# A change to a kernel

A Trainium2 kernel in raw Bass. Each change is traced through the code before it is run; then its result is given, and at the end why.

## The inputs

From the reference program:

~~~python
kernel_name = 'mk_seq_preln_d1_jaxref_r8_e2c8a8'
~~~

The reference program's inputs, by name, type and shape:

~~~text
L0_attn_x: float32 [8, 256, 128]
L0_attn_Wqkv: float32 [3072, 128]
L0_attn_bqkv: float32 [3072]
L0_attn_Wout: float32 [128, 1024]
L0_attn_bout: float32 [128]
L0_attn_rel_k_emb: float32 [129, 64]
L0_attn_rel_v_emb: float32 [129, 64]
L0_attn_alphas_raw: float32 [3, 16]
L0_ffn_base_w: float32 [128, 128]
L0_ffn_base_b: float32 [128]
L0_ffn_lora_A: float32 [128, 8]
L0_ffn_lora_B: float32 [8, 8, 128]
L0_ffn_router_w: float32 [8, 128]
L0_ffn_router_b: float32 [8]
~~~

## The kernel

This version passes the check below. Parts that the changes do not touch are left out, as marked.

~~~python
import numpy as np
import concourse.bass as bass
from concourse import mybir
from contextlib import ExitStack
def preln_attention_ffn(nc: bass.Bass, x_d, wqkv_d, bqkv_d, wout_d, bout_d, relk_d, relv_d, relvc_d, alphas_d,
                        wffn_d, bffn_d, lorab_d, out_d):
    f32, bf16 = mybir.dt.float32, mybir.dt.bfloat16
    ALU, ACT = mybir.AluOpType, mybir.ActivationFunctionType
    AX = mybir.AxisListType
    B, N, DIM = x_d.shape
    P = 128
    VOCAB, DH = relv_d.shape
    MAXREL = (VOCAB - 1) // 2
    NP = wqkv_d.shape[1] // (3 * P)
# ... lines 15 to 17 left out
    SCALE = DH ** -0.5
    E_ = 8
    R_ = lorab_d.shape[0] // E_
    SCALING = 16 / R_
    EPS = 1e-5
    T = N // P
    TILES = B * T
    PAIRS = B * NP
    HEADS = 2 * PAIRS
    LOW = -3.0e38
    STEEP = 2.0 ** 64
# ... lines 29 to 34 left out
    FFN = DIM + E_ + R_
# ... lines 36 to 39 left out
    with ctx:
        def sb(name, shape, dt=f32):
            return ctx.enter_context(nc.sbuf_tensor(name, shape, dt))
        def sem(name):
            return ctx.enter_context(nc.semaphore(name))
        ident = sb("ident", [P, P])
# ... lines 46 to 56 left out
        rcol = sb("rcol", [P, NP, T])
# ... lines 58 to 62 left out
        wffn = sb("wffn", [P, FFN])
        bffn = sb("bffn", [P, FFN])
        lorab = sb("lorab", [P, DIM])
        x_sb = sb("x_sb", [P, TILES, DIM])
        stats = sb("stats", [P, TILES, 6])
        mv = sb("mv", [P, TILES, 2])
        std = sb("std", [P, TILES])
        rstd = sb("rstd", [P, TILES])
# ... lines 71 to 74 left out
        v_sb = [sb(f"v_sb{i}", [P, T, P]) for i in range(2)]
# ... lines 76 to 85 left out
        a_sb = [sb(f"a_sb{i}", [P, T, N]) for i in range(3)]
        aT = [sb(f"aT{i}", [P, 2, T, N]) for i in range(4)]
        clip = [sb(f"clip{i}", [P, 2, T, MAXREL]) for i in range(2)]
        diag = [sb(f"diag{i}", [P, 2, T, P]) for i in range(2)]
        diagT = [sb(f"diagT{i}", [P, 2, T, P]) for i in range(2)]
        r1T = [sb(f"r1T{i}", [P, N]) for i in range(3)]
        r2T = [sb(f"r2T{i}", [P, N]) for i in range(2)]
        r3T = [sb(f"r3T{i}", [P, N]) for i in range(2)]
# ... lines 94 to 99 stand in the diff
        ginv = sb("ginv", [P, TILES])
        gbf = sb("gbf", [P, TILES, E_], bf16)
        z_sb = sb("z_sb", [P, TILES, E_, R_])
        zT = sb("zT", [P, B, P])
        def pb(name):
            return ctx.enter_context(nc.psum_tensor(name, [P, 512], f32))
        ps_qk, ps_p0, ps_p1, ps_s0, ps_s1, ps_a, ps_d, ps_y = (
# ... lines 107 to 114 stand in the diff
        made, scratch_zero = sem("made"), sem("scratch_zero")
        relk_done, cols_done, relv_done = sem("relk_done"), sem("cols_done"), sem("relv_done")
        alpha_exp, alpha_done, wk_done, xb_done = sem("alpha_exp"), sem("alpha_done"), sem("wk_done"), sem("xb_done")
        dve_p, row_stats, var_done, std_done = sem("dve_p"), sem("row_stats"), sem("var_done"), sem("std_done")
        xn_done, xnT_ready, xnT_saved = sem("xn_done"), sem("xnT_ready"), sem("xnT_saved")
        qk_ready, qk_saved, q0_ready = sem("qk_ready"), sem("qk_saved"), sem("q0_ready")
        p_ready, band_saved, band_filled = sem("p_ready"), sem("band_saved"), sem("band_filled")
        band_out = [sem(f"band_out{i}") for i in range(4)]
        skew_in = [sem(f"skew_in{i}") for i in range(4)]
        s_ready, s_saved, s_added = sem("s_ready"), sem("s_saved"), sem("s_added")
        top_step, nmax_done = sem("top_step"), sem("nmax_done")
        limit_done, ramp_done, pen_added = sem("limit_done"), sem("ramp_done"), sem("pen_added")
        exp_done, rinv_done, normed = sem("exp_done"), sem("rinv_done"), sem("normed")
        diag_out = [sem(f"diag_out{i}") for i in range(DRING)]
        diag_in = [sem(f"diag_in{i}") for i in range(DRING)]
        t_ready, t_saved = sem("t_ready"), sem("t_saved")
        g_ready, g_saved, clipped = sem("g_ready"), sem("g_saved"), sem("clipped")
        v_ready, v_saved = sem("v_ready"), sem("v_saved")
        r1_ready, r2_ready, r3_ready = sem("r1_ready"), sem("r2_ready"), sem("r3_ready")
        r1_saved, r2_saved, r3_saved = sem("r1_saved"), sem("r2_saved"), sem("r3_saved")
        rows_ready, rows_saved = sem("rows_ready"), sem("rows_saved")
        proj_done, y_done, y_stats = sem("proj_done"), sem("y_done"), sem("y_stats")
        std2_done, yn_done, ynT_ready, ynT_saved = sem("std2_done"), sem("yn_done"), sem("ynT_ready"), sem("ynT_saved")
        f_ready, f_saved = sem("f_ready"), sem("f_saved")
# ... lines 139 to 145 stand in the diff
            return 0 <= p < PAIRS
        def past(p):
            return min(p + 1, PAIRS)
        def reach(eng, semaphore, value):
            if value > 0:
                eng.wait_ge(semaphore, value)
        def ring(eng, semaphores, i):
# ... lines 153 to 159 stand in the diff
            for g in range(GROUPS):
                sp.dma_start(x_sb[:, 4 * g:4 * g + 4, :], x_d[2 * g:2 * g + 2].rearrange("b (t p) d -> p (b t) d", p=P)
                             ).then_inc(x_in[g], 16)
                if g == 0:
                    sp.dma_start(wqkv[:, 0:2, :], wqkv_d[:, 0:2 * 3 * P].rearrange("p (h c) -> p h c", h=2)).then_inc(w_in, 16)
            sp.dma_start(wqkv[:, 2:NP, :], wqkv_d[:, 2 * 3 * P:].rearrange("p (h c) -> p h c", h=NP - 2)).then_inc(w_in2, 16)
            sp.wait_ge(made, MADE)
            for i in range(2):
                dst = bass.AP(band_d[i].tensor, DYN, [[2 * ROW, P], [ROW, 2], [1, P]])
                sp.dma_start(dst, zeros[:, 0:2 * P].rearrange("p (h c) -> p h c", h=2)).then_inc(scratch_zero, 16)
# ... lines 170 to 201 left out
            def slot(q):
# ... lines 203 to 212 left out
                if on(q + 2):
                    p = q + 2
                    for h in range(2):
                        sp.wait_ge(band_filled, p + 1)
                        ring(sp, skew_in, 2 * p + h - 4)
                        dst = bass.AP(band_d[p % 2].tensor, h * ROW, [[2 * ROW, P], [DYN + P, T], [1, DYN]])
                        sp.dma_start(dst, band[p % 2][:, h, :].rearrange("p (t c) -> p t c", t=T)
# ... lines 220 to 222 left out
                    fetch_diagonals(2 * q - 1)
            for q in SLOTS:
                slot(q)
                if q == -1:
# ... lines 227 to 237 stand in the diff
            nc.gpsimd.memset(zeros[:], 0.0).then_inc(made, 1)
            pool.wait_ge(made, 2)
            nc.gpsimd.affine_select(out=ident[:], in_=ones[:], compare_op=ALU.is_equal, fill=0.0, base=0,
                                    pattern=[[-1, P]], channel_multiplier=1).then_inc(made, 1)
            for h in range(2):
                nc.gpsimd.affine_select(out=mask[:, h, 0, :], in_=ones[:, 0:MAXREL], compare_op=ALU.is_ge, fill=0.0,
                                        base=-1, pattern=[[1, MAXREL]], channel_multiplier=-1).then_inc(made, 1)
                nc.gpsimd.affine_select(out=mask[:, h, 1, :], in_=ones[:, 0:MAXREL], compare_op=ALU.is_ge, fill=0.0,
                                        base=-1 - MAXREL, pattern=[[-1, MAXREL]], channel_multiplier=1).then_inc(made, 1)
# ... lines 247 to 252 stand in the diff
                pool.wait_ge(s_saved, g + 1)
                near = bass.AP(s_sb[g % 4][:].tensor, 0, [[T * N, P], [N + MAXREL, T], [1, WIN]])
                nc.gpsimd.tensor_tensor(near, near, skew[p % 2][:, g % 2, :, :], ALU.add).then_inc(s_added, 1)
            def negative_max(g):
                pool.wait_ge(top_step, 14 * g + 2)
                reach(pool, exp_done, T * (g - 1))
                nc.gpsimd.tensor_scalar(nmax[g % 2][:], top8[g % 2][:, :, 0], -1.0, 1.0, ALU.mult,
                                        ALU.mult).then_inc(nmax_done, 1)
            def scale_limit(g):
                pool.wait_ge(top_step, 14 * (g + 1))
                reach(pool, ramp_done, T * (g - 1))
                nc.gpsimd.tensor_scalar(limit[g % 2][:], top8[g % 2][:, :, TOPK - 1], STEEP, 1.0, ALU.mult,
                                        ALU.mult).then_inc(limit_done, 1)
# ... lines 266 to 270 left out
            def add_penalty(g):
                pool.wait_ge(ramp_done, T * (g + 1))
                nc.gpsimd.tensor_tensor(s_sb[g % 4][:], s_sb[g % 4][:], pen[g % 2][:], ALU.subtract).then_inc(pen_added, 1)
            def normalise(g):
                pool.wait_ge(rinv_done, g + 1)
                for t in range(T):
                    nc.gpsimd.tensor_scalar(a_sb[g % 3][:, t, :], a_sb[g % 3][:, t, :], rinv[g % 2][:, t:t + 1], 1.0,
                                            ALU.mult, ALU.mult).then_inc(normed, 1)
            def clip_block(p):
                pool.wait_ge(t_saved, 2 * p + 2)
                reach(pool, r1_ready, 2 * (p - 1))
                src = bass.AP(aT[p % 4][:].tensor, MAXREL, [[2 * T * N, P], [T * N, 2], [N + MAXREL, T], [1, MAXREL]])
                nc.gpsimd.tensor_tensor(clip[p % 2][:], src, mask[:], ALU.mult).then_inc(clipped, 1)
            def slot(q):
# ... lines 285 to 298 left out
                if on(q):
                    scale_limit(2 * q)
                    negative_max(2 * q + 1)
                    add_penalty(2 * q)
                if on(q + 1):
                    add_skew(2 * q + 2)
                if on(q):
                    normalise(2 * q)
            def scale_wout(i):
                pool.wait_ge(alpha_done, 1)
                pool.wait_ge(wout_in, 16 * 2)
                nc.gpsimd.tensor_tensor(wk[:, i, :, :], wout[:], al[:, :, i:i + 1].to_broadcast([P, NP, DIM]),
                                        ALU.mult).then_inc(wk_done, 1)
            def add_bout(g):
# ... lines 313 to 329 stand in the diff
                                        (bqkv[:], bqkv_d.rearrange("p (h c) -> p h c", h=NP), cols_in)):
                act.dma_start(dst, src).then_inc(semaphore, 16)
            act.wait_ge(var_done, 1)
            nc.scalar.activation(std[:, 0:4], mv[:, 0:4, 1], ACT.Sqrt).then_inc(std_done, 1)
            def save_xnT(g):
                act.wait_ge(xnT_ready, g + 1)
                nc.scalar.copy(xnT[:, g * 4 * P:(g + 1) * 4 * P], ps_y[:]).then_inc(xnT_saved, 1)
            def save_aT(g):
                p = g // 2
                act.wait_ge(t_ready, g + 1)
                reach(act, r3_ready, 2 * (p - 3))
                nc.scalar.copy(aT[p % 4][:, g % 2, :, :].rearrange("p c n -> p (c n)"), ps_a[:]).then_inc(t_saved, 1)
            def ramp(g):
                act.wait_ge(limit_done, g + 1)
                reach(act, pen_added, g - 1)
                for t in range(T):
                    nc.scalar.activation(pen[g % 2][:, t, :], s_sb[g % 4][:, t, :], ACT.Relu, bias=limit[g % 2][:, t:t + 1],
                                         scale=-STEEP).then_inc(ramp_done, 1)
            def exponent(g):
                act.wait_ge(pen_added, g + 1)
                act.wait_ge(nmax_done, g + 1)
                reach(act, t_ready, g - 2)
                ring(act, diag_out, g - 3)
                reach(act, rinv_done, g - 1)
                for t in range(T):
                    nc.scalar.activation(a_sb[g % 3][:, t, :], s_sb[g % 4][:, t, :], ACT.Exp, bias=nmax[g % 2][:, t:t + 1],
                                         scale=1.0, accum_out=rsum[g % 2][:, t:t + 1]).then_inc(exp_done, 1)
            def save_queries(p):
                hp = p % NP
# ... lines 359 to 363 left out
                nc.scalar.activation(q_sb[p % 3][:], ps_qk[:, 0:N], ACT.Identity, bias=bqkv[:, hp, 0:1],
                                     scale=1.0).then_inc(qk_saved, 1)
                if p == 0:
                    act.wait_ge(qk_ready, 1)
                ps_k = ps_a[:, 0:N] if p == 0 else ps_qk[:, N:2 * N]
                nc.scalar.activation(k_sb[p % 3][:], ps_k, ACT.Identity, bias=kcol[:, hp:hp + 1],
                                     scale=SCALE).then_inc(qk_saved, 1)
            def save_band(p):
                for h in range(2):
                    ring(act, band_out, 2 * p + h - 4)
                    act.wait_ge(p_ready, 2 * p + h + 1)
                    nc.scalar.copy(band[p % 2][:, h, FILL:FILL + 2 * P], ps_p[h][:, 0:2 * P]).then_inc(band_saved, 1)
            def save_scores(p):
                for h in range(2):
# ... lines 378 to 383 stand in the diff
                if on(q + 3):
                    save_queries(q + 3)
                if on(q + 2):
# ... lines 387 to 436 stand in the diff
            act.wait_ge(var_done, 2)
            nc.scalar.activation(std[:, 4:TILES], mv[:, 4:TILES, 1], ACT.Sqrt).then_inc(std_done, 1)
            for q in (-2, -1):
                save_band(q + 2)
                if on(q + 1):
                    save_scores(q + 1)
                save_queries(q + 3)
# ... lines 444 to 467 stand in the diff
            def own(ins):
                steps[0] += 1
                ins.then_inc(dve_p, 1)
                dve.wait_ge(dve_p, steps[0])
            def moments(a, e):
                for i in range(a, e):
                    if i % 4 == 0:
                        dve.wait_ge(x_in[i // 4], 16)
                    nc.vector.bn_stats(stats[:, i, :], x_sb[:, i, :]).then_inc(row_stats, 1)
                for i in range(a, e):
                    dve.wait_ge(row_stats, a + i + 1)
                    nc.vector.bn_aggr(mv[:, i, :], stats[:, i, :]).then_inc(row_stats, 1)
# ... lines 480 to 529 left out
            def add_projection(b):
                i = slice(T * b, T * (b + 1))
                dve.wait_ge(xb_done, GROUPS)
                dve.wait_ge(proj_done, NP * (b + 1))
                nc.vector.tensor_tensor(y_sb[:, i, :], ps_y[:, 0:T * DIM].rearrange("p (t c) -> p t c", t=T), y_sb[:, i, :],
                                        ALU.add).then_inc(y_done, 1)
            def row_moments(b):
                n = 2 * TILES + 2 * T * b
                dve.wait_ge(y_done, b + 1)
                for t in range(T):
                    nc.vector.bn_stats(stats[:, T * b + t, :], y_sb[:, T * b + t, :]).then_inc(row_stats, 1)
# ... lines 541 to 546 stand in the diff
                    dve.wait_ge(alpha_exp, 1)
# ... lines 548 to 597 stand in the diff
            def normal_columns(g):
                pe.wait_ge(xn_done, 4 * (g + 1))
                reach(pe, xnT_saved, g)
                for i in range(4):
                    last = transpose(ps_y[:, i * P:(i + 1) * P], xn[:, 4 * g + i, :], ident[:])
                last.then_inc(xnT_ready, 1)
            def attention_columns(g):
                pe.wait_ge(normed, T * (g + 1))
                reach(pe, t_saved, g)
                for c in range(T):
                    for t in range(T):
                        last = transpose(ps_a[:, c * N + t * P:c * N + (t + 1) * P],
                                         a_sb[g % 3][:, t, c * P:(c + 1) * P], ident[:])
                last.then_inc(t_ready, 1)
            def queries_and_keys(p):
                b, hp = divmod(p, NP)
# ... lines 614 to 626 left out
            def values(p):
                b, hp = divmod(p, NP)
                pe.wait_ge(qk_saved, 2 * past(p + 4))
                reach(pe, v_saved, p)
                for c in range(T):
                    last = mm(ps_v[:, c * P:(c + 1) * P], xnT[:, b * N + c * P:b * N + (c + 1) * P],
                              wqkv[:, hp, 2 * P:3 * P], start=True, stop=True)
                last.then_inc(v_ready, 1)
# ... lines 635 to 657 left out
            def diagonal_columns(p):
                for g in (2 * p, 2 * p + 1):
                    ring(pe, diag_in, g)
                reach(pe, rows_saved, p)
                for h in range(2):
                    for t in range(T):
                        last = transpose(ps_d[:, (h * T + t) * P:(h * T + t + 1) * P], diag[p % 2][:, h, t, :], ident[:])
                last.then_inc(g_ready, 1)
            def first_power(p):
                pe.wait_ge(v_saved, p + 1)
                pe.wait_ge(t_saved, 2 * p + 2)
                pe.wait_ge(g_saved, p + 1)
                pe.wait_ge(clipped, p + 1)
                for c in range(T):
                    for h in range(2):
                        d = slice(h * DH, (h + 1) * DH)
                        mm(ps_r1[d, 0:N], v_sb[p % 2][:, c, d], aT[p % 4][:, h, c, :], start=(c == 0), stop=False)
                for t in range(T):
                    for h in range(2):
                        d = slice(h * DH, (h + 1) * DH)
                        mm(ps_r1[d, t * P:(t + 1) * P], relv[:, t, :], diagT[p % 2][:, h, t, :], start=False, stop=False)
                for h in range(2):
                    d = slice(h * DH, (h + 1) * DH)
                    mm(ps_r1[d, MAXREL:MAXREL + P], clipv[:], clip[p % 2][:, h, :, :].rearrange("p t n -> p (t n)"),
                       start=False, stop=True).then_inc(r1_ready, 1)
            def next_power(ps, r, i, p, ready):
                for c in range(T):
                    for h in range(2):
                        d = slice(h * DH, (h + 1) * DH)
                        last = mm(ps[d, 0:N], r[:, i, c, d], aT[p % 4][:, h, c, :], start=(c == 0), stop=(c == T - 1))
                        if c == T - 1:
                            last.then_inc(ready, 1)
            def project(p):
                b, hp = divmod(p, NP)
                pe.wait_ge(wk_done, ORDER)
                pe.wait_ge(r1_saved, 2 * p + 2)
                pe.wait_ge(r2_saved, p + 1)
                if hp == 0:
                    reach(pe, y_done, b)
                for i, r in enumerate((r1T[p % 3], r2T[p % 2], r3T[p % 2])):
                    if i == 2:
                        pe.wait_ge(r3_saved, p + 1)
                    for t in range(T):
# ... lines 701 to 706 stand in the diff
                if on(q + 2):
                    relative_keys(q + 2)
                if on(q + 1):
                    scores(q + 1)
                if on(q - 1):
                    attention_columns(2 * q - 2)
# ... lines 713 to 729 stand in the diff
                    attention_columns(2 * q - 1)
# ... lines 731 to 745 stand in the diff
            for q in (-2, -1):
                relative_keys(q + 2)
                if on(q + 1):
# ... lines 749 to 795 stand in the diff
    import concourse.bacc as bacc
    from concourse.bass_utils import run_bass_kernel_spmd
    f = {k: np.asarray(v) for k, v in dict(
        x=L0_attn_x, wqkv=L0_attn_Wqkv, bqkv=L0_attn_bqkv, wout=L0_attn_Wout, bout=L0_attn_bout,
# ... lines 800 to 829 left out
~~~

## The check

Each version is built for the chip and then run in the instruction-level simulator with its race detector on. The run must end, and the outputs must be finite and agree with the reference within bounds. A version can fail by a data race, a semaphore race, a deadlock, NaN or inf, wrong values, a read of memory that it has not written, or a refusal by the build. The simulator fills memory that was never written with NaN and refuses most reads of bytes that still belong to an earlier tile.

## Change 1, to the kernel above

~~~diff
--- before.py
+++ after.py
@@ -94,6 +94,8 @@
         rows = [sb(f"rows{i}", [P, 2, T, P]) for i in range(2)]
         y_sb, yn, ynT, o_sb = x_sb, xn, xnT, xn
         ffn = sb("ffn", [P, TILES, FFN])
+        warm = sb("warm", [P, 1])
+        shift = sb("shift", [P, TILES])
         lmax = sb("lmax", [P, TILES])
         gate = sb("gate", [P, TILES, E_])
         gsum = sb("gsum", [P, TILES])
@@ -107,8 +109,10 @@
             pb(n) for n in ("ps_qk", "ps_p0", "ps_p1", "ps_s0", "ps_s1", "ps_a", "ps_d", "ps_y"))
         ps_p, ps_s = [ps_p0, ps_p1], [ps_s0, ps_s1]
         ps_v, ps_r1, ps_r2, ps_r3, ps_rows = ps_qk, ps_d, ps_p1, ps_p0, ps_d
-        ps_x, ps_f = [ps_s0, ps_s1], [ps_p0, ps_p1]
-        ps_l = [ps_qk, ps_a, ps_d, ps_y]
+        ps_x = [ps_s0, ps_s1, ps_s0, ps_s1, ps_qk]
+        ps_f = [ps_s0, ps_s1, ps_s0, ps_s1, ps_s0, ps_s1, ps_s0, ps_a]
+        ps_z = [ps_qk, ps_a, ps_d]
+        ps_l = [ps_s0, ps_s1, ps_qk, ps_a, ps_p0, ps_p1]
         x_in = [sem(f"x_in{g}") for g in range(TILES // 4)]
         relk_in, cols_in, w_in, w_in2, late_in, wout_in, ffn_in = (
             sem(n) for n in ("relk_in", "cols_in", "w_in", "w_in2", "late_in", "wout_in", "ffn_in"))
@@ -139,7 +143,7 @@
         lmax_done, gate_exp = sem("lmax_done"), sem("gate_exp")
         z_done, zT_ready, zT_saved = sem("z_done"), sem("zT_ready"), sem("zT_saved")
         l_ready, o_done = sem("l_ready"), sem("o_done")
-        by_done = sem("by_done")
+        by_done, warmed = sem("by_done"), sem("warmed")
         out_sent = sem("out_sent")
         block = ctx.enter_context(nc.Block())
         def on(p):
@@ -153,7 +157,8 @@
             if i >= 0:
                 eng.wait_ge(semaphores[i % len(semaphores)], 16 * (i // len(semaphores) + 1))
         SLOTS = range(-3, PAIRS + 4)
-        MADE = 1 + 1 + 1 + 4 + 1 + 1
+        MADE = 1 + 1 + 1 + 4 + 1 + 1 + 1
+        DONE = TILES - T
         GROUPS = TILES // 4
         @block.sync
         def _(sp):
@@ -227,11 +232,10 @@
                     load_wout()
                 if q == 2:
                     load_ffn()
-            for h in range(2):
-                sp.wait_ge(o_done, T * (h + 1))
-                sp.dma_start(out_d[h * B // 2:(h + 1) * B // 2].rearrange("b (t p) d -> p (b t) d", p=P),
-                             o_sb[:, h * TILES // 2:(h + 1) * TILES // 2, :]).then_inc(out_sent, 16)
-            sp.wait_ge(out_sent, 32)
+            for i, (a, e) in enumerate(((0, 4), (4, B - 1), (B - 1, B))):
+                sp.wait_ge(o_done, T * (i + 1))
+                sp.dma_start(out_d[a:e].rearrange("b (t p) d -> p (b t) d", p=P), o_sb[:, T * a:T * e, :]).then_inc(out_sent, 16)
+            sp.wait_ge(out_sent, 48)
         @block.gpsimd
         def _(pool):
             nc.gpsimd.memset(ones[:], 1.0).then_inc(made, 1)
@@ -247,6 +251,7 @@
             pool.wait_ge(made, 7)
             nc.gpsimd.tensor_scalar(mask[:, :, 1, :], mask[:, :, 1, :], -1.0, 1.0, ALU.mult, ALU.mult).then_inc(made, 1)
             nc.gpsimd.memset(bffn[:, DIM + E_:FFN], 0.0).then_inc(made, 1)
+            nc.gpsimd.memset(warm[:], 1.0).then_inc(made, 1)
             def add_skew(g):
                 p = g // 2
                 ring(pool, skew_in, g)
@@ -313,17 +318,42 @@
                 pool.wait_ge(xn_done, TILES)
                 nc.gpsimd.tensor_tensor(x_sb[:, 4 * g:4 * g + 4, :], x_sb[:, 4 * g:4 * g + 4, :],
                                         bout[:].unsqueeze(1).to_broadcast([P, 4, DIM]), ALU.add).then_inc(xb_done, 1)
-            for q in SLOTS:
+            def second_normal(a, e):
+                for i in range(a, e):
+                    nc.gpsimd.tensor_scalar(yn[:, i, :], y_sb[:, i, :], rstd[:, i:i + 1], shift[:, i:i + 1], ALU.mult,
+                                            ALU.add).then_inc(yn_done, 1)
+            def add_base(i, a, e):
+                pool.wait_ge(f_saved, e // T)
+                pool.wait_ge(y_done, e // T)
+                nc.gpsimd.tensor_tensor(y_sb[:, a:e, :], y_sb[:, a:e, :], ffn[:, a:e, 0:DIM], ALU.add).then_inc(by_done, 1)
+            for q in range(-3, PAIRS - 1):
                 slot(q)
                 if 1 <= q <= ORDER:
                     scale_wout(q - 1)
                 if ORDER < q <= ORDER + GROUPS:
                     add_bout(q - ORDER - 1)
-            for g in range(GROUPS):
-                pool.wait_ge(f_saved, 2 * g + 2)
-                pool.wait_ge(y_done, B)
-                nc.gpsimd.tensor_tensor(y_sb[:, 4 * g:4 * g + 4, :], y_sb[:, 4 * g:4 * g + 4, :],
-                                        ffn[:, 4 * g:4 * g + 4, 0:DIM], ALU.add).then_inc(by_done, 1)
+            q = PAIRS - 1
+            scale_limit(2 * q - 1)
+            clip_block(q - 2)
+            negative_max(2 * q)
+            add_penalty(2 * q - 1)
+            add_skew(2 * q + 1)
+            normalise(2 * q - 1)
+            scale_limit(2 * q)
+            negative_max(2 * q + 1)
+            add_penalty(2 * q)
+            pool.wait_ge(y_stats, 2)
+            second_normal(0, 4)
+            normalise(2 * q)
+            scale_limit(2 * q + 1)
+            clip_block(q - 1)
+            add_penalty(2 * q + 1)
+            second_normal(4, 8)
+            normalise(2 * q + 1)
+            second_normal(8, DONE)
+            clip_block(q)
+            for i, (a, e) in enumerate(((0, 4), (4, 8), (8, DONE), (DONE, TILES))):
+                add_base(i, a, e)
         @block.scalar
         def _(act):
             for dst, src, semaphore in ((relk[0:DH, :], relk_d, relk_in), (relk[DH:P, :], relk_d, relk_in),
@@ -378,6 +408,37 @@
                     act.wait_ge(s_ready, 2 * p + h + 1)
                     reach(act, exp_done, T * (2 * p + h - 3))
                     nc.scalar.copy(s_sb[(2 * p + h) % 4][:].rearrange("p t n -> p (t n)"), ps_s[h][:]).then_inc(s_saved, 1)
+            def save_diagonals(p):
+                act.wait_ge(g_ready, p + 1)
+                reach(act, r1_ready, 2 * (p - 1))
+                nc.scalar.copy(diagT[p % 2][:].rearrange("p h t n -> p (h t n)"), ps_d[:]).then_inc(g_saved, 1)
+            def save_values(p):
+                act.wait_ge(v_ready, p + 1)
+                reach(act, r1_ready, 2 * (p - 1))
+                nc.scalar.copy(v_sb[p % 2][:].rearrange("p t d -> p (t d)"), ps_v[:, 0:N]).then_inc(v_saved, 1)
+            def save_first(p):
+                hp = p % NP
+                act.wait_ge(r1_ready, 2 * p + 2)
+                reach(act, proj_done, p - 2)
+                for t in range(T):
+                    nc.scalar.activation(r1T[p % 3][:, t * P:(t + 1) * P], ps_r1[:, t * P:(t + 1) * P], ACT.Identity,
+                                         bias=rcol[:, hp, t:t + 1], scale=1.0).then_inc(r1_saved, 1)
+            def save_second(p):
+                act.wait_ge(r2_ready, 2 * p + 2)
+                reach(act, proj_done, p - 1)
+                nc.scalar.copy(r2T[p % 2][:], ps_r2[:, 0:N]).then_inc(r2_saved, 1)
+            def save_third(p):
+                act.wait_ge(r3_ready, 2 * p + 2)
+                reach(act, proj_done, p - 1)
+                nc.scalar.copy(r3T[p % 2][:], ps_r3[:, 0:N]).then_inc(r3_saved, 1)
+            def save_rows(q):
+                i = q - 2
+                a, e = (0 if on(q - 2) else 1), (2 if on(q - 3) else 1)
+                act.wait_ge(rows_ready, i + 1)
+                reach(act, r2_ready, 2 * (i - 1))
+                reach(act, r3_ready, 2 * (i - 2))
+                nc.scalar.copy(rows[i % 2][:, a:e, :, :].rearrange("p r t d -> p (r t d)"),
+                               ps_rows[:, a * N:e * N]).then_inc(rows_saved, 1)
             def slot(q):
                 if on(q - 1):
                     ramp(2 * q - 1)
@@ -387,50 +448,38 @@
                     save_band(q + 2)
                 if on(q - 1):
                     exponent(2 * q - 1)
-                if on(q - 1):
                     save_aT(2 * q - 2)
                 if on(q - 2):
-                    p = q - 2
-                    act.wait_ge(g_ready, p + 1)
-                    reach(act, r1_ready, 2 * (p - 1))
-                    nc.scalar.copy(diagT[p % 2][:].rearrange("p h t n -> p (h t n)"), ps_d[:]).then_inc(g_saved, 1)
+                    save_diagonals(q - 2)
                 if on(q + 1):
                     save_scores(q + 1)
                 if on(q):
                     ramp(2 * q)
                 if on(q - 3):
-                    p = q - 3
-                    act.wait_ge(r2_ready, 2 * p + 2)
-                    reach(act, proj_done, p - 1)
-                    nc.scalar.copy(r2T[p % 2][:], ps_r2[:, 0:N]).then_inc(r2_saved, 1)
+                    save_second(q - 3)
                 if on(q - 4):
-                    p = q - 4
-                    act.wait_ge(r3_ready, 2 * p + 2)
-                    reach(act, proj_done, p - 1)
-                    nc.scalar.copy(r3T[p % 2][:], ps_r3[:, 0:N]).then_inc(r3_saved, 1)
+                    save_third(q - 4)
                 if on(q - 2):
-                    p, hp = q - 2, (q - 2) % NP
-                    act.wait_ge(r1_ready, 2 * p + 2)
-                    reach(act, proj_done, p - 2)
-                    for t in range(T):
-                        nc.scalar.activation(r1T[p % 3][:, t * P:(t + 1) * P], ps_r1[:, t * P:(t + 1) * P], ACT.Identity,
-                                             bias=rcol[:, hp, t:t + 1], scale=1.0).then_inc(r1_saved, 1)
+                    save_first(q - 2)
                 if on(q):
                     exponent(2 * q)
                 if on(q - 1):
-                    p = q - 1
                     save_aT(2 * q - 1)
-                    act.wait_ge(v_ready, p + 1)
-                    reach(act, r1_ready, 2 * (p - 1))
-                    nc.scalar.copy(v_sb[p % 2][:].rearrange("p t d -> p (t d)"), ps_v[:, 0:N]).then_inc(v_saved, 1)
-                if on(q - 2) or on(q - 3):
-                    i = q - 2
-                    a, e = (0 if on(q - 2) else 1), (2 if on(q - 3) else 1)
-                    act.wait_ge(rows_ready, i + 1)
-                    reach(act, r2_ready, 2 * (i - 1))
-                    reach(act, r3_ready, 2 * (i - 2))
-                    nc.scalar.copy(rows[i % 2][:, a:e, :, :].rearrange("p r t d -> p (r t d)"),
-                                   ps_rows[:, a * N:e * N]).then_inc(rows_saved, 1)
+                    save_values(q - 1)
+                if on(q - 2):
+                    save_rows(q)
+            def root(a, e):
+                nc.scalar.activation(std[:, a:e], mv[:, a:e, 1], ACT.Sqrt).then_inc(std2_done, 1)
+            def save_ynT(g, a, e):
+                act.wait_ge(ynT_ready, g + 1)
+                nc.scalar.copy(ynT[:, a * P:e * P], ps_x[g][:, 0:(e - a) * P]).then_inc(ynT_saved, 1)
+            def gate_weights(i, a, e):
+                act.wait_ge(lmax_done, i + 1)
+                nc.scalar.activation(gate[:, a:e, :], gate[:, a:e, :], ACT.Exp).then_inc(gate_exp, 1)
+            def save_zT(i, a, e):
+                act.wait_ge(zT_ready, i + 1)
+                nc.scalar.mul(zT[:, a:e, :].rearrange("p b n -> p (b n)"), ps_z[i][:, 0:(e - a) * P],
+                              SCALING).then_inc(zT_saved, 1)
             save_xnT(0)
             act.wait_ge(cols_done, 1)
             save_queries(0)
@@ -444,24 +493,48 @@
             act.wait_ge(late_in, 16 * 8)
             nc.scalar.activation(al[:], al[:], ACT.Exp, scale=-1.0).then_inc(alpha_exp, 1)
             act.wait_ge(relv_done, 2 * T + 1)
-            for q in range(0, PAIRS + 4):
+            for q in range(0, PAIRS):
                 slot(q)
                 if 0 <= q < GROUPS - 1:
                     save_xnT(q + 1)
-            act.wait_ge(y_stats, 1)
-            nc.scalar.activation(std[:], mv[:, :, 1], ACT.Sqrt).then_inc(std2_done, 1)
-            for g in range(GROUPS):
-                act.wait_ge(ynT_ready, g + 1)
-                nc.scalar.copy(ynT[:, g * 4 * P:(g + 1) * 4 * P], ps_x[g % 2][:]).then_inc(ynT_saved, 1)
-            for h in range(2):
-                a = h * TILES // 2
-                act.wait_ge(lmax_done, h + 1)
-                nc.scalar.activation(gate[:, a:a + TILES // 2, :], gate[:, a:a + TILES // 2, :],
-                                     ACT.Exp).then_inc(gate_exp, 1)
-            for h in range(2):
-                act.wait_ge(zT_ready, h + 1)
-                nc.scalar.mul(zT[:, h * B // 2:(h + 1) * B // 2, :].rearrange("p b n -> p (b n)"), ps_x[h][:],
-                              SCALING).then_inc(zT_saved, 1)
+                if q == PAIRS - 2:
+                    act.wait_ge(y_stats, 1)
+                    root(0, DONE)
+            q = PAIRS
+            ramp(2 * q - 1)
+            save_aT(2 * q - 2)
+            save_diagonals(q - 2)
+            save_ynT(0, 0, 4)
+            save_ynT(1, 4, 8)
+            exponent(2 * q - 1)
+            save_second(q - 3)
+            save_third(q - 4)
+            save_first(q - 2)
+            save_ynT(2, 8, 12)
+            save_ynT(3, 12, DONE)
+            save_values(q - 1)
+            save_aT(2 * q - 1)
+            save_rows(q)
+            save_second(q - 2)
+            save_third(q - 3)
+            save_diagonals(q - 1)
+            save_first(q - 1)
+            save_rows(q + 1)
+            save_second(q - 1)
+            save_third(q - 2)
+            gate_weights(0, 0, DONE)
+            save_rows(q + 2)
+            nc.scalar.activation(warm[:, 0:1], warm[:, 0:1], ACT.Sqrt).then_inc(warmed, 1)
+            save_third(q - 1)
+            save_zT(0, 0, 4)
+            save_zT(1, 4, B - 1)
+            act.wait_ge(y_stats, 3)
+            root(DONE, TILES)
+            act.wait_ge(warmed, 1)
+            nc.scalar.activation(warm[:, 0:1], warm[:, 0:1], ACT.Exp).then_inc(warmed, 1)
+            save_ynT(4, DONE, TILES)
+            gate_weights(1, DONE, TILES)
+            save_zT(2, B - 1, B)
         @block.vector
         def _(dve):
             steps = [0]
@@ -541,6 +614,35 @@
                 for t in range(T):
                     dve.wait_ge(row_stats, n + t + 1)
                     nc.vector.bn_aggr(mv[:, T * b + t, :], stats[:, T * b + t, :]).then_inc(row_stats, 1)
+            def ready_variance(a, e):
+                dve.wait_ge(row_stats, 2 * TILES + 2 * e)
+                nc.vector.tensor_scalar(mv[:, a:e, 1], mv[:, a:e, 1], EPS, None, ALU.add).then_inc(y_stats, 1)
+            def add_layer_bias(b):
+                dve.wait_ge(f_ready, b + 1)
+                nc.vector.tensor_tensor(ffn[:, T * b:T * (b + 1), :],
+                                        ps_f[b][:, 0:T * FFN].rearrange("p (t c) -> p t c", t=T),
+                                        bffn[:].unsqueeze(1).to_broadcast([P, T, FFN]), ALU.add).then_inc(f_saved, 1)
+            def low_rank(i, a, e):
+                n = e - a
+                dve.wait_ge(f_saved, e // T)
+                own(nc.vector.tensor_reduce(lmax[:, a:e], ffn[:, a:e, DIM:DIM + E_], AX.X, ALU.max))
+                nc.vector.tensor_tensor(gate[:, a:e, :], ffn[:, a:e, DIM:DIM + E_],
+                                        lmax[:, a:e].unsqueeze(2).to_broadcast([P, n, E_]), ALU.subtract).then_inc(lmax_done, 1)
+                dve.wait_ge(gate_exp, i + 1)
+                own(nc.vector.tensor_reduce(gsum[:, a:e], gate[:, a:e, :], AX.X, ALU.add))
+                own(nc.vector.reciprocal(ginv[:, a:e], gsum[:, a:e]))
+                own(nc.vector.tensor_tensor(gbf[:, a:e, :], gate[:, a:e, :],
+                                            ginv[:, a:e].unsqueeze(2).to_broadcast([P, n, E_]), ALU.mult))
+                nc.vector.tensor_tensor(z_sb[:, a:e, :, :], gbf[:, a:e, :].unsqueeze(3).to_broadcast([P, n, E_, R_]),
+                                        ffn[:, a:e, DIM + E_:FFN].unsqueeze(2).to_broadcast([P, n, E_, R_]),
+                                        ALU.mult).then_inc(z_done, 1)
+            def send_rows(i, a, e):
+                dve.wait_ge(by_done, (2, 3, 4)[i])
+                for t in range(T):
+                    dve.wait_ge(l_ready, T * i + t + 1)
+                    nc.vector.tensor_tensor(o_sb[:, T * a + t:T * e:T, :],
+                                            ps_l[T * i + t][:, 0:(e - a) * DIM].rearrange("p (i d) -> p i d", d=DIM),
+                                            y_sb[:, T * a + t:T * e:T, :], ALU.add).then_inc(o_done, 1)
             for g in range(HEADS):
                 top(g)
                 if g == 0:
@@ -548,50 +650,35 @@
                     own(nc.vector.tensor_scalar(al[:], al[:], 1.0, None, ALU.add))
                     nc.vector.reciprocal(al[:], al[:]).then_inc(alpha_done, 1)
                 q = g // 2
+                if g == 2 * (PAIRS - 3):
+                    ready_variance(0, DONE)
+                if g == 2 * (PAIRS - 1) - 1:
+                    dve.wait_ge(std2_done, 1)
+                    own(nc.vector.reciprocal(rstd[:, 0:DONE], std[:, 0:DONE]))
+                    nc.vector.scalar_tensor_tensor(shift[:, 0:DONE], mv[:, 0:DONE, 0], -1.0, rstd[:, 0:DONE], ALU.mult,
+                                                   ALU.mult).then_inc(y_stats, 1)
                 if g % 2 == 0 and q >= NP + 4 and q % NP == 4:
                     add_projection(q // NP - 1)
                     row_moments(q // NP - 1)
             divide(HEADS - 1)
+            dve.wait_ge(ffn_in, 64)
+            for b in range(B - 1):
+                add_layer_bias(b)
+            low_rank(0, 0, DONE)
             add_projection(B - 1)
             row_moments(B - 1)
             dve.wait_ge(row_stats, 4 * TILES)
-            nc.vector.tensor_scalar(mv[:, :, 1], mv[:, :, 1], EPS, None, ALU.add).then_inc(y_stats, 1)
-            dve.wait_ge(std2_done, 1)
-            own(nc.vector.reciprocal(rstd[:], std[:]))
-            for i in range(TILES):
+            nc.vector.tensor_scalar(mv[:, DONE:TILES, 1], mv[:, DONE:TILES, 1], EPS, None, ALU.add).then_inc(y_stats, 1)
+            send_rows(0, 0, 4)
+            dve.wait_ge(std2_done, 2)
+            own(nc.vector.reciprocal(rstd[:, DONE:TILES], std[:, DONE:TILES]))
+            for i in range(DONE, TILES):
                 nc.vector.tensor_scalar(yn[:, i, :], y_sb[:, i, :], mv[:, i, 0:1], rstd[:, i:i + 1],
                                         ALU.subtract, ALU.mult).then_inc(yn_done, 1)
-            dve.wait_ge(ffn_in, 64)
-            for b in range(B):
-                dve.wait_ge(f_ready, b + 1)
-                nc.vector.tensor_tensor(ffn[:, T * b:T * (b + 1), :],
-                                        ps_f[b % 2][:, 0:T * FFN].rearrange("p (t c) -> p t c", t=T),
-                                        bffn[:].unsqueeze(1).to_broadcast([P, T, FFN]), ALU.add).then_inc(f_saved, 1)
-                if b % (B // 2) == B // 2 - 1:
-                    h = b // (B // 2)
-                    i = slice(h * TILES // 2, (h + 1) * TILES // 2)
-                    dve.wait_ge(f_saved, b + 1)
-                    own(nc.vector.tensor_reduce(lmax[:, i], ffn[:, i, DIM:DIM + E_], AX.X, ALU.max))
-                    nc.vector.tensor_tensor(gate[:, i, :], ffn[:, i, DIM:DIM + E_],
-                                            lmax[:, i].unsqueeze(2).to_broadcast([P, TILES // 2, E_]),
-                                            ALU.subtract).then_inc(lmax_done, 1)
-            for h in range(2):
-                i = slice(h * TILES // 2, (h + 1) * TILES // 2)
-                dve.wait_ge(gate_exp, h + 1)
-                own(nc.vector.tensor_reduce(gsum[:, i], gate[:, i, :], AX.X, ALU.add))
-                own(nc.vector.reciprocal(ginv[:, i], gsum[:, i]))
-                own(nc.vector.tensor_tensor(gbf[:, i, :], gate[:, i, :],
-                                            ginv[:, i].unsqueeze(2).to_broadcast([P, TILES // 2, E_]), ALU.mult))
-                nc.vector.tensor_tensor(z_sb[:, i, :, :], gbf[:, i, :].unsqueeze(3).to_broadcast([P, TILES // 2, E_, R_]),
-                                        ffn[:, i, DIM + E_:FFN].unsqueeze(2).to_broadcast([P, TILES // 2, E_, R_]),
-                                        ALU.mult).then_inc(z_done, 1)
-            for h in range(2):
-                dve.wait_ge(by_done, 2 * (h + 1))
-                for t in range(T):
-                    dve.wait_ge(l_ready, T * h + t + 1)
-                    a, e = h * TILES // 2 + t, (h + 1) * TILES // 2
-                    nc.vector.tensor_tensor(o_sb[:, a:e:T, :], ps_l[T * h + t][:].rearrange("p (i d) -> p i d", d=DIM),
-                                            y_sb[:, a:e:T, :], ALU.add).then_inc(o_done, 1)
+            send_rows(1, 4, B - 1)
+            add_layer_bias(B - 1)
+            low_rank(1, DONE, TILES)
+            send_rows(2, B - 1, B)
         @block.tensor
         def _(pe):
             mm, transpose = nc.tensor.matmul, nc.tensor.transpose
@@ -701,6 +788,25 @@
                         last = mm(ps_y[:, t * DIM:(t + 1) * DIM], r[:, t * P:(t + 1) * P], wk[:, i, hp, :],
                                   start=(hp == 0 and i == 0 and t == 0), stop=(hp == NP - 1 and i == ORDER - 1 and t == T - 1))
                 last.then_inc(proj_done, 1)
+            def second_power(p):
+                pe.wait_ge(rows_saved, p + 1)
+                pe.wait_ge(band_saved, 2 * past(p + 5))
+                reach(pe, r2_saved, p)
+                next_power(ps_r2, rows[p % 2], 0, p, r2_ready)
+            def third_power(p):
+                pe.wait_ge(rows_saved, p + 2)
+                pe.wait_ge(band_saved, 2 * past(p + 6))
+                reach(pe, r3_saved, p)
+                next_power(ps_r3, rows[(p + 1) % 2], 1, p, r3_ready)
+            def powers_back(q):
+                pe.wait_ge(r1_saved, 2 * past(q - 2))
+                reach(pe, r2_saved, q - 2)
+                for i, r in ((0, r1T[(q - 2) % 3]), (1, r2T[(q - 3) % 2])):
+                    if on(q - 2 - i):
+                        for t in range(T):
+                            last = transpose(ps_rows[:, (i * T + t) * P:(i * T + t + 1) * P], r[:, t * P:(t + 1) * P],
+                                             ident[:])
+                last.then_inc(rows_ready, 1)
             def slot(q):
                 if on(q + 3):
                     queries_and_keys(q + 3)
@@ -713,17 +819,9 @@
                 if on(q - 2):
                     diagonal_columns(q - 2)
                 if on(q - 3):
-                    p = q - 3
-                    pe.wait_ge(rows_saved, p + 1)
-                    pe.wait_ge(band_saved, 2 * past(p + 5))
-                    reach(pe, r2_saved, p)
-                    next_power(ps_r2, rows[p % 2], 0, p, r2_ready)
+                    second_power(q - 3)
                 if on(q - 4):
-                    p = q - 4
-                    pe.wait_ge(rows_saved, p + 2)
-                    pe.wait_ge(band_saved, 2 * past(p + 6))
-                    reach(pe, r3_saved, p)
-                    next_power(ps_r3, rows[(p + 1) % 2], 1, p, r3_ready)
+                    third_power(q - 4)
                 if on(q - 2):
                     first_power(q - 2)
                 if on(q - 1):
@@ -731,15 +829,36 @@
                     values(q - 1)
                 if on(q - 4):
                     project(q - 4)
-                if on(q - 2) or on(q - 3):
-                    pe.wait_ge(r1_saved, 2 * past(q - 2))
-                    reach(pe, r2_saved, q - 2)
-                    for i, r in ((0, r1T[(q - 2) % 3]), (1, r2T[(q - 3) % 2])):
-                        if on(q - 2 - i):
-                            for t in range(T):
-                                last = transpose(ps_rows[:, (i * T + t) * P:(i * T + t + 1) * P], r[:, t * P:(t + 1) * P],
-                                                 ident[:])
-                    last.then_inc(rows_ready, 1)
+                if on(q - 2):
+                    powers_back(q)
+            def second_columns(g, a, e):
+                pe.wait_ge(yn_done, e)
+                reach(pe, ynT_saved, g - 1)
+                for i in range(a, e):
+                    last = transpose(ps_x[g][:, (i - a) * P:(i - a + 1) * P], yn[:, i, :], ident[:])
+                last.then_inc(ynT_ready, 1)
+            def layer(b):
+                pe.wait_ge(ynT_saved, 4 if b < B - 1 else 5)
+                reach(pe, f_saved, b - 1)
+                for t in range(T):
+                    i = b * T + t
+                    last = mm(ps_f[b][:, t * FFN:(t + 1) * FFN], ynT[:, i * P:(i + 1) * P], wffn[:], start=True, stop=True)
+                last.then_inc(f_ready, 1)
+            def middle_columns(i, a, e):
+                pe.wait_ge(z_done, 1 if e < B else 2)
+                for b in range(a, e):
+                    last = transpose(ps_z[i][:, (b - a) * P:(b - a + 1) * P],
+                                     z_sb[:, T * b:T * (b + 1), :, :].rearrange("p t e r -> p (t e r)"), ident[:])
+                last.then_inc(zT_ready, 1)
+            def experts(i, a, e):
+                pe.wait_ge(zT_saved, i + 1)
+                for b in range(a, e):
+                    for t in range(T):
+                        z = slice(t * E_ * R_, (t + 1) * E_ * R_)
+                        last = mm(ps_l[T * i + t][:, (b - a) * DIM:(b - a + 1) * DIM], zT[z, b, :], lorab[z, :],
+                                  start=True, stop=True)
+                        if b == e - 1:
+                            last.then_inc(l_ready, 1)
             pe.wait_ge(made, MADE)
             normal_columns(0)
             queries_and_keys(0)
@@ -749,47 +868,52 @@
                     scores(q + 1)
                 queries_and_keys(q + 3)
             pe.wait_ge(relv_done, 2 * T + 1)
-            for q in range(0, PAIRS + 4):
+            for q in range(0, PAIRS):
                 slot(q)
                 if 0 <= q < GROUPS - 1:
                     normal_columns(q + 1)
-            def layer(b):
-                pe.wait_ge(ynT_saved, b // 2 + 1)
-                if b >= 2:
-                    pe.wait_ge(f_saved, b - 1)
-                for t in range(T):
-                    i = b * T + t
-                    last = mm(ps_f[b % 2][:, t * FFN:(t + 1) * FFN], ynT[:, i * P:(i + 1) * P], wffn[:],
-                              start=True, stop=True)
-                last.then_inc(f_ready, 1)
+            q = PAIRS
             pe.wait_ge(ffn_in, 64)
-            for g in range(GROUPS):
-                pe.wait_ge(yn_done, 4 * (g + 1))
-                if g >= 2:
-                    pe.wait_ge(ynT_saved, g - 1)
-                for i in range(4):
-                    last = transpose(ps_x[g % 2][:, i * P:(i + 1) * P], yn[:, 4 * g + i, :], ident[:])
-                last.then_inc(ynT_ready, 1)
-                if g:
-                    layer(2 * g - 2)
-                    layer(2 * g - 1)
-            layer(B - 2)
+            attention_columns(2 * q - 2)
+            second_columns(0, 0, 4)
+            diagonal_columns(q - 2)
+            second_power(q - 3)
+            third_power(q - 4)
+            second_columns(1, 4, 8)
+            first_power(q - 2)
+            values(q - 1)
+            second_columns(2, 8, 12)
+            project(q - 4)
+            attention_columns(2 * q - 1)
+            powers_back(q)
+            second_columns(3, 12, DONE)
+            second_power(q - 2)
+            third_power(q - 3)
+            layer(0)
+            diagonal_columns(q - 1)
+            layer(1)
+            first_power(q - 1)
+            layer(2)
+            project(q - 3)
+            powers_back(q + 1)
+            layer(3)
+            layer(4)
+            second_power(q - 1)
+            third_power(q - 2)
+            layer(5)
+            powers_back(q + 2)
+            layer(6)
+            project(q - 2)
+            third_power(q - 1)
+            middle_columns(0, 0, 4)
+            middle_columns(1, 4, B - 1)
+            project(q - 1)
+            experts(0, 0, 4)
+            experts(1, 4, B - 1)
+            second_columns(4, DONE, TILES)
             layer(B - 1)
-            for h in range(2):
-                pe.wait_ge(z_done, h + 1)
-                for k in range(B // 2):
-                    b = h * B // 2 + k
-                    last = transpose(ps_x[h][:, k * P:(k + 1) * P],
-                                     z_sb[:, T * b:T * (b + 1), :, :].rearrange("p t e r -> p (t e r)"), ident[:])
-                last.then_inc(zT_ready, 1)
-            for h in range(2):
-                pe.wait_ge(zT_saved, h + 1)
-                for t in range(T):
-                    z = slice(t * E_ * R_, (t + 1) * E_ * R_)
-                    for k in range(B // 2):
-                        last = mm(ps_l[T * h + t][:, k * DIM:(k + 1) * DIM], zT[z, h * B // 2 + k, :], lorab[z, :],
-                                  start=True, stop=True)
-                    last.then_inc(l_ready, 1)
+            middle_columns(2, B - 1, B)
+            experts(2, B - 1, B)
 def kernel(L0_attn_x, L0_attn_Wqkv, L0_attn_bqkv, L0_attn_Wout, L0_attn_bout, L0_attn_rel_k_emb,
            L0_attn_rel_v_emb, L0_attn_alphas_raw, L0_ffn_base_w, L0_ffn_base_b, L0_ffn_lora_A, L0_ffn_lora_B,
            L0_ffn_router_w, L0_ffn_router_b):
~~~

### Trace

1. The diff, in its order.
   - SBUF: `warm` [P,1] and `shift` [P,TILES] are added, 4 + 64 bytes per partition.
   - PSUM aliases: `ps_x` has 5 entries, `ps_f` 8, `ps_z` 3. `ps_l = [ps_s0, ps_s1, ps_qk, ps_a, ps_p0, ps_p1]`.
   - Semaphores: `warmed` is new, `MADE` grows by 1, and `DONE = TILES - T`.
   - SP: three output DMAs, waits on `o_done` of 2, 4, 6, and `out_sent` 48.
   - Pool: `memset(warm)`, `second_normal` and `add_base`, with the tail unrolled.
   - ACT: save helpers, `root`, `save_ynT`, `gate_weights`, `save_zT`, table warmers, unrolled tail.
   - DVE: `ready_variance`, `add_layer_bias`, `low_rank`, `send_rows`, with batches 0..B-2 ahead of batch B-1.
   - PE: `second_columns`, `layer`, `middle_columns`, `experts`, unrolled tail.

2. Sizes. `ps_f` has eight entries indexed by b, so B = 8. With T = 2, TILES = 16 and DONE = 14. The old `ps_l` view of a 512-column bank as four batches gives DIM = 128. The value of NP is set by the input. `q % NP == 4` in the passing code needs NP > 4; NP = 8 fits the placement of `ready_variance`.

3. Made and space. The waits on `made` of 2 and 7 come before the new memset. The count of memsets and selects rises by one, as `MADE` does. 68 bytes of growth is small. `warm` is first read by ACT late in the tail, behind PE results that follow `pe.wait_ge(made, MADE)`. Closed.

4. Early statistics. Batch 6 gets its moments at q = 7·NP + 4 = PAIRS-4 for NP = 8. `ready_variance(0, DONE)` at q = PAIRS-3 waits `row_stats` ≥ 32 + 28 = 60, already issued. ACT takes `root(0, DONE)` after slot PAIRS-2. DVE waits `std2_done` 1 at g = 2·PAIRS-3. For that slot's `exponent(2 * q)` ACT needs no `top` past g = 2·PAIRS-3, which DVE issues before that wait, so there is no cycle. Pool waits `y_stats` 2, raised with `shift`, while `rstd` was finished by `own`.

5. Does `ynT` (= `xnT`) get overwritten while still needed? `save_ynT(0..3)` writes tiles 0..13. The late reader `values(PAIRS-1)` has b = 7 and reads tiles 14, 15. `save_ynT(4)` writes those only after `ynT_ready` 5, later on PE than `values`. No overlap.

6. Is `ps_s0` free for `second_columns(0, 0, 4)`? It follows `attention_columns(2 * q - 2)`, which waits for `normed` of head 2·PAIRS-2, and that head's score copy out of `ps_s0` was its source. For `ps_s1`, `yn_done` 8 comes from Pool after `add_penalty(2·PAIRS-1)`. Both are ordered. The next writes wait `ynT_saved` g-1, and `layer(b)` waits `ynT_saved` 4 and `f_saved` b-1, which frees the bank used two layers earlier.

7. Deadlock trace of the tail, q = PAIRS.
   - PE `second_columns(1)` needs `yn_done` 8, which needs `ramp(2q-1)`; that is first in the ACT tail.
   - `second_columns(2)` needs `yn_done` 12, behind `normalise(2q-1)`, behind ACT `exponent(2q-1)`, which stands after `save_ynT(1)`. PE has supplied that.
   - `first_power(q-1)` needs `v_saved` q, `t_saved` 2q, `clipped` q; Pool's last `clip_block` gives the last.
   - `third_power(q-1)` needs `rows_saved` q+1, from `save_rows(q + 2)` after `gate_weights(0)`. That needs `layer(6)`, earlier on PE.
   - `middle_columns(0)` needs `z_done` 1, from `low_rank(0)`, before DVE reaches `add_projection(B - 1)`.
   - `experts(0)` follows `project(q-1)`, and `send_rows(0)` waits `l_ready` 1 and 2 and `by_done` 2.
   No cycle appears in the printed lines.

8. Counts. Pool gives `by_done` 1..4 for tiles 0-3, 4-7, 8-13, 14-15. `send_rows` waits 2, 3, 4, which covers tiles to 7, 13, 15. Slice `9:14:2` has 3 entries, matching (e-a) = 3. `yn_done` reaches 14 from Pool, then 16 from DVE. DVE adds only after `proj_done` of the final `project`, later on PE than the wait for 14. No mixed increment meets a wait.

9. Banks at the very end, bank `ps_qk`. `middle_columns(0)` writes `ps_z[0]` = `ps_qk`, and ACT copies it. `experts(1, 4, B - 1)` waits `zT_saved` 2, then writes `ps_l[2]` = `ps_qk` and `ps_l[3]` = `ps_a`, 384 columns each, raising `l_ready` to 3 and 4. PE's next call is `second_columns(4, DONE, TILES)`, writing `ps_x[4][:, 0:256]`, and `ps_x[4]` is `ps_qk` again. What holds it until the expert sums are read?

10. The waits in that call are `pe.wait_ge(yn_done, e)` with e = 16 and `reach(pe, ynT_saved, g - 1)` with value 3. `ynT_saved` 3 was met long before. For `yn_done` 16 the DVE order decides: `send_rows(0, 0, 4)`, the `std2_done` 2 wait, reciprocal, two `yn` writes that bring `yn_done` to 16, and only then `send_rows(1, 4, B - 1)`. That call reads `ps_l[2][:, 0:384]`, the bytes PE is now allowed to overwrite. Its own waits are `by_done` 3 and `l_ready` 3, already given by `experts(1)`. PE has no wait on `o_done`. The PE write and the DVE read are therefore unordered from the second `yn` write onward.

11. `ps_a` has the same question. `layer(B - 1)` writes `ps_f[7]` = `ps_a`, columns 0:288, after `ynT_saved` 5 and `f_saved` 6. `f_saved` 6 is old, and `ynT_saved` 5 depends on ACT's copy of `ps_qk`. DVE's t = 1 read of `ps_l[3]` = `ps_a` is tied to neither. ACT's `save_ynT(4)` read of `ps_qk` can also overlap the DVE read in that bank. The Trainium skill's page "PSUM — Partial Sum Buffer" states that two engines on one bank and quadrant at once is a collision, reads against reads included.

12. Could an indirect chain close it? The path DVE `yn` → PE transposes → ACT copy contains no completion of `send_rows(1)`. The next wait reflecting it is on `f_saved` 8, which concerns later work. `experts(2)` uses `ps_p0` and `ps_p1`, so those banks are clear.

13. Forecast. The dependency walk finds no hang and the new operands look legal. The certain fault is the reuse of `ps_qk` by `second_columns(4, ...)` with `send_rows(1, ...)` still to read it, repeated on `ps_a` by `layer(B - 1)`. Values could be corrupted too, but the race detector should meet the unordered write and read first.

Verdict before the run: it fails with a data race (chance of passing: 4 in 100).

### Result

The version failed with a data race.

~~~text
PsumBankConflict: PSUM bank conflict (core 0): PE WRITE(ps_qk) and the earlier DVE READ(ps_qk) both use PSUM bank 0, partitions 0-31, and nothing orders them: the earlier instruction is DVE instruction #2045 and engine PE is only synchronized with DVE instructions through #2044.
Prior Instruction I-12130 : DVE TensorTensor wait:S[l_ready]>=3 out=[dt.float32@xn_set+1024:[[2048, 128], [256, 3], [1, 128]]] in=[dt.float32@ps_qk_set:[[512, 128], [1, 384]], dt.float32@x_sb_set+1024:[[2048, 128], [256, 3], [1, 128]]] op=AluOpType.add  update:S[o_done]++1
Current Instruction I-17805 :  PE Matmult wait:S[ynT_saved]>=3 out=[dt.float32@ps_qk_set:[[512, 128], [1, 128]]] in=[dt.float32@ident_set:[[128, 128], [1, 128]], dt.float32@xn_set+1792:[[2048, 128], [1, 128]]] start_tensor_calc=True stop_tensor_calc=True is_transpose=True tile_size=(128, 128) tile_position=(0, 0) 
~~~

## Trying a fix

Steps 9 and 10 found it: I-17805 is the first transpose of `second_columns(4, DONE, TILES)`, holding only `ynT_saved` 3; I-12130, DVE #2045, is the `ps_qk` read of `send_rows(1, 4, B - 1)`. Waiting for `o_done` 4 also covers step 11's `ps_a` reuse.

~~~diff
--- before.py
+++ after.py
@@ -911,4 +911,5 @@
             experts(0, 0, 4)
             experts(1, 4, B - 1)
+            pe.wait_ge(o_done, 2 * T)
             second_columns(4, DONE, TILES)
             layer(B - 1)
~~~

`o_done` 4 comes only after both reads of `send_rows(1, 4, B - 1)`, so PE, and the ACT copy behind `ynT_ready` 5, follow them. Those reads need `l_ready` 4 and `by_done` 3, which need nothing from PE after the new wait, so no cycle arises. No space is added. The last expert banks `ps_p0` and `ps_p1` and the middle bank `ps_d` are drained earlier. Left-out lines or wrong values remain the risk. Chance of passing: 90 in 100.

The patched version passed the check.

The run confirms that ordering PE behind `o_done` 4 passes the check; the patched version was not run on a chip. The patch cures the `ps_qk` fault and, by the code, the `ps_a` reuse. "holding only `ynT_saved` 3" is false: the call also waits for `yn_done` 16. The transposes need only `o_done` 3, and `layer(B - 1)` needs 4, so the transposes' overlap with the second add is given up.

## Why change 1 failed

The deciding rule is in the message: two engines use one PSUM bank and quadrant and nothing orders them; the Trainium skill's "PSUM — Partial Sum Buffer" says that on the chip two engines in one bank and quadrant at once raise `PSUM_COLLISION`, and colliding readers mostly get wrong data. In the passing kernel `ps_l` was `ps_qk, ps_a, ps_d, ps_y`, and nothing in the tail wrote those banks after the expert sums. A chip is exposed; not run.

The trace in hindsight. The forecast was right. Steps 9 and 10 decided it. Step 10 has one false clause: "`by_done` 3 and `l_ready` 3, already given by `experts(1)`"; `by_done` 3 comes from Pool's `add_base`. Step 12 is false in "The next wait reflecting it is on `f_saved` 8": SP's wait on `o_done` 4 reflects it directly, and PE's own next such wait is `z_done` 2. Steps 2 and 4 rest on the guess NP = 8. The result settles the `ps_qk` doubt. The `ps_a` race and the ACT read against the DVE read of step 11 follow from the code, but no run names them; the patched version has neither.

To carry over. When a tail is reordered and PSUM aliases are re-dealt, check for each bank and quadrant that the next access by another engine is ordered, directly or through other waits, after the last access to the old contents completes; an increment from an instruction just before that access on the same engine does not cover it.
